# A change to a kernel

A Trainium2 kernel in Tile for eight cores. Each change is traced through the code before it is run; then its result is given, and at the end why.

## The inputs

From the reference program:

~~~python
kernel_name = 'mk_sandwich_d1_jaxref_r4_623ace'
~~~

The reference program's inputs, by name, type and shape, before any split over the cores:

~~~text
L0_attn_x: bfloat16 [2, 2048, 256]
L0_attn_ln1_g: bfloat16 [256]
L0_attn_ln1_b: bfloat16 [256]
L0_attn_ln2_g: bfloat16 [256]
L0_attn_ln2_b: bfloat16 [256]
L0_attn_time_decay: bfloat16 [256]
L0_attn_time_first: bfloat16 [256]
L0_attn_time_mix_k: bfloat16 [256]
L0_attn_time_mix_v: bfloat16 [256]
L0_attn_time_mix_r: bfloat16 [256]
L0_attn_att_Wk: bfloat16 [256, 256]
L0_attn_att_Wv: bfloat16 [256, 256]
L0_attn_att_Wr: bfloat16 [256, 256]
L0_attn_att_Wo: bfloat16 [256, 256]
L0_attn_cm_k: bfloat16 [256]
L0_attn_cm_r: bfloat16 [256]
L0_attn_ffn_Wk: bfloat16 [1024, 256]
L0_attn_ffn_Wr: bfloat16 [256, 256]
L0_attn_ffn_Wv: bfloat16 [256, 1024]
L0_ffn_ln1_g: bfloat16 [256]
L0_ffn_ln1_b: bfloat16 [256]
L0_ffn_ln2_g: bfloat16 [256]
L0_ffn_ln2_b: bfloat16 [256]
L0_ffn_Wq: bfloat16 [256, 256]
L0_ffn_Wk: bfloat16 [256, 256]
L0_ffn_Wv: bfloat16 [256, 256]
L0_ffn_Wo: bfloat16 [256, 256]
L0_ffn_Wg: bfloat16 [256, 8]
L0_ffn_W1: bfloat16 [8, 256, 1024]
L0_ffn_b1: bfloat16 [8, 1024]
L0_ffn_W2: bfloat16 [8, 1024, 256]
L0_ffn_b2: bfloat16 [8, 256]
~~~

## The kernel

This version passes the check below. Parts that the changes do not touch are left out, as marked.

~~~python
import contextlib
import math
import ml_dtypes
import numpy as np
from concourse import bass, mybir
F = mybir.dt.float32
HB = mybir.dt.bfloat16
FH = mybir.dt.float16
AF = mybir.ActivationFunctionType
ALU = mybir.AluOpType
AX = mybir.AxisListType
PSUM = bass.MemoryType.PSUM
EPS = 1e-5
GAMMA = 3.4
L_LO, L_HI = 1e-28, 1e30
NEG = -1e38
LS, LS_LN = 2.0 ** -40, -40 * math.log(2.0)
def input_shard_spec():
    return {}
def _tables():
    tab = np.zeros((8, 26), np.float32)
    for pid in range(8):
# ... lines 23 to 32 left out
def kernel(tc, ins, outs):
    nc = tc.nc
    out = outs[0]
    A = lambda n: ins["L0_attn_" + n]
    B = lambda n: ins["L0_ffn_" + n]
    ALL = [list(range(8))]
    V, S, G, T, SY = nc.vector, nc.scalar, nc.gpsimd, nc.tensor, nc.sync
# ... lines 40 to 51 left out
    with tc.tile_pool(name="cp", bufs=1) as cp, contextlib.ExitStack() as _stk:
        astk = contextlib.ExitStack()
        ap = astk.enter_context(tc.tile_pool(name="ap", bufs=1))
        xf = A("x")[:, :, :].rearrange("b t c -> (b t) c")
        def wload(name, src, eng, rows, pool=cp):
            t = pool.tile([128, rows // 128, src.shape[1]], HB, name=name)
            eng.dma_start(out=t[:], in_=src[:, :].rearrange("(n p) c -> p n c", p=128))
            return t
        identb = cp.tile([128, 128], HB, name="identb")
        S.dma_start(out=identb[:], in_=c_eyeb[:, :])
# ... lines 62 to 65 left out
        xo = cp.tile([128, 4, 256], HB, name="xo")
        xh = cp.tile([2, 256], HB, name="xh")
# ... lines 68 to 72 left out
        tab = cp.tile([128, 26], F, name="tab")
        perm = cp.tile([2, 2], HB, name="perm")
        SY.dma_start(out=perm[:], in_=c_perm[:, :])
        SY.dma_start(out=tab[:], in_=c_tab[bass.ds(pid, 1), :].to_broadcast([128, 26]))
        prow = cp.tile([7, 256], HB, name="prow")
        prow2 = cp.tile([8, 256], HB, name="prow2")
# ... lines 79 to 86 left out
        iota = ap.tile([128, 513], F, name="iota")
# ... lines 88 to 91 left out
        fv_r = wload("fv_r", A("ffn_Wv"), SY, 256, ap)
        ind8t = cp.tile([128, 32], HB, name="ind8t")
        SY.dma_start(out=ind8t[:], in_=c_ind8[:, :])
        floor = cp.tile([64, 1], F, name="floor")
# ... lines 96 to 98 left out
        wv = wload("wv", B("Wv"), SY, 256)
        wo = wload("wo", B("Wo"), SY, 256)
        wg = wload("wg", B("Wg"), SY, 256)
        b1r = cp.tile([64, 128], HB, name="b1r")
        SY.dma_start(out=b1r[:], in_=B("b1")[:, :].rearrange("e (n f) -> (e n) f", f=128))
        b2t = cp.tile([8, 256], HB, name="b2t")
        SY.dma_start(out=b2t[:], in_=B("b2")[:, :])
        y = cp.tile([128, 4, 256], F, name="y")
        z0 = cp.tile([128, 4, 256], F, name="z0")
        hmask, hneg = tab[:, 24:25], tab[:, 25:26]
        def bn(pool, src, n, P=128, tag=""):
            mv = pool.tile([P, n, 2], F, name="mv" + tag)
            for i in range(n):
                st = pool.tile([P, 6], F, name="st" + tag, bufs=4)
                V.bn_stats(st[:], src(i))
                V.bn_aggr(mv[:, i, :], st[:])
            return mv
        def rstd(pool, mv, n, scale, bias, P=128, tag=""):
            r = pool.tile([P, n], F, name="rs" + tag)
            S.activation(r[:], mv[:, :, 1], AF.Ln, scale=scale, bias=bcol(bias)[:P, :])
            S.activation(r[:], r[:], AF.Exp, scale=-0.5)
            return r
        bc = {}
        def bcol(v):
            if v not in bc:
                t = cp.tile([128, 1], F, name="bc%d" % len(bc))
                V.memset(t[:], v)
                bc[v] = t
            return bc[v]
# ... lines 128 to 134 left out
        onesb = cp.tile([128, 128], HB, name="onesb")
        V.memset(onesb[:], 1.0)
        Kt = cp.tile([128, 8, 512], FH, name="Kt")
        Qt = cp.tile([128, 8, 512], FH, name="Qt")
        wz = ap.tile([128, 512], HB, name="wz")
        V.memset(wz[:], 0.0)
        Va = cp.tile([128, 8, 4, 2, 32], FH, name="Va")
# ... lines 142 to 146 left out
        with astk, tc.tile_pool(name="aps", bufs=1, space=PSUM) as pp:
            def tp():
                return pp.tile([128, 2, 512], FH, name="tp", bufs=2)
            def mm():
                return pp.tile([128, 512], F, name="mm", bufs=4)
            identh = cp.tile([128, 128], FH, name="identh")
# ... lines 153 to 158 left out
            def parts(mvx, sx, n, P, tag):
                nm = ap.tile([P, n], F, name="nm" + tag)
                V.scalar_tensor_tensor(nm[:], mvx[:, :, 0], -1.0, sx[:], op0=ALU.mult, op1=ALU.mult)
                res = []
                for q, src in enumerate((sx, nm)):
                    hb = ap.tile([P, n], HB, name="hb%d%s" % (q, tag))
                    lo = ap.tile([P, n], F, name="lo%d%s" % (q, tag))
                    V.tensor_copy(hb[:], src[:])
                    V.tensor_sub(lo[:], src[:], hb[:])
                    res += [src, lo]
                return res
            pk = parts(mv, s2, 4, 128, "a")
            pkh = parts(mvh, s2h, 1, 2, "h")
            dg = ap.tile([128, 4, 4, 128], HB, name="dg")
# ... lines 173 to 175 left out
            dgh = ap.tile([2, 4, 2], HB, name="dgh")
            for q in range(4):
                V.tensor_scalar(dgh[:, q, :], perm[:], pkh[q][:, 0:1], None, op0=ALU.mult)
            ptp = pp.tile([128, 2, 16], HB, name="sm", bufs=1)
            for ct in range(2):
                T.transpose(ptp[:, ct, 0:7], prow[:, ct * 128:(ct + 1) * 128], identb[:7, :7])
            pT = cp.tile([128, 2, 16], F, name="pT")
            pT2 = cp.tile([128, 2, 8], F, name="pT2")
            V.tensor_copy(pT[:, :, 0:7], ptp[:, :, 0:7])
            par = lambda i, ct: pT[:, ct, i:i + 1] if i < 7 else pT2[:, ct, i - 7:i - 6]
            wdec = cp.tile([128, 2], F, name="wdec")
            S.activation(wdec[:], pT[:, :, 5], AF.Exp)
            V.tensor_scalar(wdec[:], wdec[:], -1.0, None, op0=ALU.mult)
            C1, C2 = 25.0, 55.0
            uc = cp.tile([128, 2], F, name="uc")
            V.tensor_scalar(uc[:], pT[:, :, 6], C1, None, op0=ALU.add)
            zps = [mm(), mm()]
            zph = pp.tile([128, 2, 2], F, name="sm", bufs=1)
            for ct in range(2):
                cs_ = slice(ct * 128, (ct + 1) * 128)
                for i in range(4):
                    for q in range(4):
                        T.matmul(zps[ct][:, i * 128:(i + 1) * 128], lhsT=xo[:, i, cs_] if q < 2 else onesb[:], rhs=dg[:, i, q, :],
                                 start=q == 0, stop=q == 3)
                for q in range(4):
                    T.matmul(zph[:, ct, :], lhsT=xh[:, cs_] if q < 2 else onesb[0:2, :], rhs=dgh[:, q, :], start=q == 0, stop=q == 3)
            iw = ap.tile([128, 2, 513], F, name="iw")
            for ot in range(2):
                S.activation(iw[:, ot], iota[:], AF.Copy, scale=wdec[:, ot:ot + 1])
            def wT(dst_fn, src, nrow, ncol):
                for ct in range(ncol):
                    for r0 in range(0, nrow, 4):
                        n = min(4, nrow - r0)
                        t = pp.tile([128, 512], HB, name="tw", bufs=2, tag="tp")
                        for r in range(n):
                            T.transpose(t[:, r * 128:(r + 1) * 128], src[:, r0 + r, ct * 128:(ct + 1) * 128], identb[:])
                        dst_fn(ct, r0 * 128, n * 128, t)
            wT3 = ap.tile([128, 3, 2, 256], HB, name="wT3")
            for j, wr_ in enumerate((wk_r, wv_r, wr_r)):
                wT(lambda ct, o, n, t, j=j: S.copy(wT3[:, j, ct, :], t[:, :256]), wr_, 2, 2)
            xaT = ap.tile([128, 2, 514], F, name="xaT")
            for ct in range(2):
                V.tensor_scalar(xaT[:, ct, 0:2], zph[:, ct, :], par(0, ct), par(1, ct), op0=ALU.mult, op1=ALU.add)
            V.tensor_scalar(xaT[:, :, 0:2], xaT[:, :, 0:2], hmask, None, op0=ALU.mult)
            S.activation(xaT[:, 0, 2:514], zps[0][:], AF.Identity, scale=par(0, 0), bias=par(1, 0))
            V.tensor_scalar(xaT[:, 1, 2:514], zps[1][:], par(0, 1), par(1, 1), op0=ALU.mult, op1=ALU.add)
            df = ap.tile([128, 2, 513], F, name="df")
            x32 = ap.tile([128, 2, 2, 513], F, name="x32")
            xhi = ap.tile([128, 3, 2, 513], FH, name="xhi")
            xlo = ap.tile([128, 2, 2, 513], FH, name="xlo")
# ... lines 226 to 232 left out
            kS = ap.tile([128, 2, 513], F, name="kS")
            vS = ap.tile([128, 2, 513], F, name="vS")
            er = ap.tile([128, 2, 513], F, name="er")
            psh = pp.tile([128, 6], F, name="sm", bufs=1)
# ... lines 237 to 260 left out
            wps = pp.tile([128, 512], F, name="wps", bufs=1)
            for _ in range(30):
                T.matmul(wps[:], lhsT=wz[:, 0:128], rhs=wz[:], start=True, stop=True)
            st = ap.tile([128, 3, 2, 513], F, name="st")
# ... lines 265 to 271 left out
            e1 = ap.tile([128, 2, 511], F, name="e1")
            e2 = ap.tile([128, 2, 511], F, name="e2")
            e2v = ap.tile([128, 2, 511], F, name="e2v")
# ... lines 275 to 285 left out
            sm = ap.tile([128, 3, 2], F, name="smr")
            V.tensor_copy(sm[:], st[:, :, :, 512])
            sall = ap.tile([128, 8, 3, 2], F, name="sall")
# ... lines 289 to 292 left out
            m1 = ap.tile([128, 2, 513], F, name="m1")
            E2 = ap.tile([128, 2, 513], F, name="E2")
# ... lines 295 to 306 left out
            cw = ap.tile([128, 2, 8], F, name="cw")
            for ot in range(2):
                V.scalar_tensor_tensor(cw[:, ot, :], tab[:, 0:8], wdec[:, ot:ot + 1], tab[:, 16:24], op0=ALU.mult, op1=ALU.add)
            pall = ap.tile([128, 2, 8], F, name="pall")
            V.tensor_add(pall[:], cw[:], sall[:, :, 2, :].rearrange("p r o -> p o r"))
            pm = ap.tile([128, 2], F, name="pm")
# ... lines 313 to 319 left out
            ab = ap.tile([128, 2, 2], F, name="ab")
            V.tensor_mul(pall[:], pall[:], tab[:, 8:16].unsqueeze(1).to_broadcast([128, 2, 8]))
            for s_ in range(2):
                abx = ap.tile([128, 2, 8], F, name="abx", bufs=2)
                V.tensor_mul(abx[:], pall[:], sall[:, :, s_, :].rearrange("p r o -> p o r"))
                V.reduce_sum(ab[:, s_, :], abx[:], axis=AX.X)
            rw = ap.tile([128, 2, 513], FH, name="rw")
            for ot in range(2):
                V.scalar_tensor_tensor(d1[:, ot], E[:, ot], ab[:, 1, ot:ot + 1], d1[:, ot], op0=ALU.mult, op1=ALU.add)
                S.activation(d1[:, ot], d1[:, ot], AF.Ln, scale=LS, bias=bcol(LS)[:, :])
                V.scalar_tensor_tensor(n1[:, ot], E[:, ot], ab[:, 0, ot:ot + 1], n1[:, ot], op0=ALU.mult, op1=ALU.add)
                V.tensor_add(d1[:, ot], d1[:, ot], er[:, ot])
                S.activation(d1[:, ot], d1[:, ot], AF.Exp, scale=-1.0, bias=bcol(LS_LN)[:, :])
                V.tensor_mul(rw[:, ot], n1[:, ot], d1[:, ot])
            ptp2 = pp.tile([128, 2, 8], HB, name="sm", bufs=1)
            for ct in range(2):
                T.transpose(ptp2[:, ct, :], prow2[:, ct * 128:(ct + 1) * 128], identb[:8, :8])
            V.tensor_copy(pT2[:], ptp2[:])
            V.tensor_copy(identh[:], identb[:])
            b1p = pp.tile([128, 64], HB, name="tw", bufs=2, tag="tp")
            T.transpose(b1p[:], b1r[:], identb[:64, :64])
            b1T = cp.tile([128, 64], F, name="b1T")
            V.tensor_copy(b1T[:], b1p[:])
            woT = ap.tile([128, 2, 256], HB, name="woT")
            wT(lambda ct, o, n, t: S.copy(woT[:, ct, o:o + n], t[:, :n]), wo_r, 2, 2)
            fkT = ap.tile([128, 2, 1024], HB, name="fkT")
            wT(lambda ct, o, n, t: S.mul(fkT[:, ct, o:o + n], t[:, :n], 0.0625), fk_r, 8, 2)
            frT = ap.tile([128, 2, 256], HB, name="frT")
            wT(lambda ct, o, n, t: S.copy(frT[:, ct, o:o + n], t[:, :n]), fr_r, 2, 2)
            fvT = ap.tile([128, 8, 256], HB, name="fvT")
            c256 = ap.tile([128, 1], F, name="c256")
            V.tensor_scalar(c256[:], ab[:, 0, 0:1], 0.0, 256.0, op0=ALU.mult, op1=ALU.add)
            wT(lambda ct, o, n, t: S.activation(fvT[:, ct, o:o + n], t[:, :n], AF.Copy, scale=c256[:, :]), fv_r, 2, 8)
            x0 = y
            x0h = ap.tile([2, 256], F, name="x0h")
            nm1 = ap.tile([128, 4], F, name="nm1")
            nm1h = ap.tile([2, 1], F, name="nm1h")
# ... lines 357 to 360 left out
            x0b = ap.tile([128, 2, 4, 256], FH, name="x0b")
            G.tensor_copy(x0b[:, 0], x0[:])
            G.tensor_sub(x0b[:, 1], x0[:], x0b[:, 0])
            G.tensor_scalar(x0h[:], xh[:], s1h[:], nm1h[:], op0=ALU.mult, op1=ALU.add)
            x1 = z0
            x1h = ap.tile([1, 256], F, name="x1h")
            psx = mm()
            for ot in range(2):
                T.matmul(psx[0:1, :256], lhsT=rw[:, ot, 0:1], rhs=woT[:, ot, :], start=ot == 0, stop=ot == 1)
            V.tensor_add(x1h[:], psx[0:1, :256], x0h[0:1, :])
            xps = []
            for i in range(4):
                ps = mm()
                for q in range(2):
                    T.matmul(ps[:, :256], lhsT=identh[:], rhs=x0b[:, q, i, :], start=q == 0, stop=False)
                for ot in range(2):
                    T.matmul(ps[:, :256], lhsT=rw[:, ot, 1 + i * 128:1 + (i + 1) * 128], rhs=woT[:, ot, :], start=False, stop=ot == 1)
                xps.append(ps)
            mv2h = bn(ap, lambda i: x1h[:, :], 1, P=1, tag="h")
            mv2 = bn(ap, lambda i: xps[i][:, :256], 4, tag="a")
            t2h = rstd(ap, mv2h, 1, 1.0, EPS, P=1, tag="h2")
            t2 = rstd(ap, mv2, 4, 1.0, EPS, tag="a2")
            nm2 = ap.tile([128, 4], F, name="nm2")
            V.scalar_tensor_tensor(nm2[:], mv2[:, :, 0], -1.0, t2[:], op0=ALU.mult, op1=ALU.mult)
            z2 = ap.tile([128, 4, 256], FH, name="zz")
            z2h = ap.tile([1, 256], FH, name="z2h")
            V.tensor_scalar(z2h[:], x1h[:], mv2h[:, 0, 0:1], t2h[:], op0=ALU.subtract, op1=ALU.mult)
            for i in range(4):
                if i % 2:
                    V.tensor_scalar(z2[:, i, :], xps[i][:, :256], t2[:, i:i + 1], nm2[:, i:i + 1], op0=ALU.mult, op1=ALU.add)
                else:
                    S.activation(z2[:, i, :], xps[i][:, :256], AF.Identity, scale=t2[:, i:i + 1], bias=nm2[:, i:i + 1])
            for i in range(4):
                S.copy(x1[:, i, :], xps[i][:, :256])
            xcT = ap.tile([128, 2, 513], FH, name="xcT")
            zt = tp()
            zth = pp.tile([128, 2, 2], FH, name="sm", bufs=1)
            for ct in range(2):
                T.transpose(zth[:, ct, 0:1], z2h[:, ct * 128:(ct + 1) * 128], identh[0:1, 0:1])
                for i in range(4):
                    T.transpose(zt[:, ct, i * 128:(i + 1) * 128], z2[:, i, ct * 128:(ct + 1) * 128], identh[:])
            for ct in range(2):
                V.tensor_scalar(xcT[:, ct, 0:1], zth[:, ct, 0:1], par(7, ct), par(8, ct), op0=ALU.mult, op1=ALU.add)
                if ct:
                    V.tensor_scalar(xcT[:, ct, 1:513], zt[:, ct, :], par(7, ct), par(8, ct), op0=ALU.mult, op1=ALU.add)
                else:
                    S.activation(xcT[:, ct, 1:513], zt[:, ct, :], AF.Identity, scale=par(7, ct), bias=par(8, ct))
            V.tensor_scalar(xcT[:, :, 0:1], xcT[:, :, 0:1], hmask, None, op0=ALU.mult)
            df2 = ap.tile([128, 2, 512], FH, name="df2")
            xk2 = ap.tile([128, 2, 512], FH, name="xk2")
            xr2 = ap.tile([128, 2, 512], FH, name="xr2")
            xr32 = iw[:, :, 0:512]
            for ct in range(2):
                V.tensor_sub(df2[:, ct], xcT[:, ct, 1:513], xcT[:, ct, 0:512])
                V.scalar_tensor_tensor(xk2[:, ct], df2[:, ct], par(9, ct), xcT[:, ct, 0:512], op0=ALU.mult, op1=ALU.add)
            for ct in range(2):
                G.tensor_scalar(xr32[:, ct], df2[:, ct], par(10, ct), 0.0, op0=ALU.mult, op1=ALU.add)
                G.tensor_add(xr2[:, ct], xr32[:, ct], xcT[:, ct, 0:512])
            kk = ap.tile([128, 8, 512], FH, name="kk")
            for h in range(8):
                ps = mm()
                for ct in range(2):
                    T.matmul(ps[:], lhsT=fkT[:, ct, h * 128:(h + 1) * 128], rhs=xk2[:, ct, :], start=ct == 0, stop=ct == 1)
                rl = ap.tile([128, 512], F, name="rl", bufs=3)
                S.activation(rl[:], ps[:], AF.Relu)
                if h % 2:
                    S.activation(kk[:, h, :], rl[:], AF.Square)
                else:
                    V.tensor_mul(kk[:, h, :], rl[:], ps[:])
            sg = ap.tile([128, 4, 256], F, name="sg")
            for i in range(4):
                ps = mm()
                for ct in range(2):
                    T.matmul(ps[:, :256], lhsT=xr2[:, ct, i * 128:(i + 1) * 128], rhs=frT[:, ct, :], start=ct == 0, stop=ct == 1)
                V.tensor_scalar(sg[:, i, :], ps[:, :256], -40.0, None, op0=ALU.max)
                S.activation(sg[:, i, :], sg[:, i, :], AF.Exp, scale=-1.0)
                S.activation(sg[:, i, :], sg[:, i, :], AF.Ln, bias=bcol(1.0)[:, :])
                S.activation(sg[:, i, :], sg[:, i, :], AF.Exp, scale=-1.0)
            x2 = x32[:].rearrange("p a b c -> p (a b c)")[:, 0:1024].rearrange("p (i c) -> p i c", i=4)
            for i in range(4):
                ps = mm()
                for h in range(8):
                    T.matmul(ps[:, :256], lhsT=kk[:, h, i * 128:(i + 1) * 128], rhs=fvT[:, h, :], start=h == 0, stop=h == 7)
                V.tensor_mul(x2[:, i, :], ps[:, :256], sg[:, i, :])
                V.tensor_add(x2[:, i, :], x2[:, i, :], x1[:, i, :])
            def rsm(mvx, i, scale, bias, tag):
                r = ap.tile([128, 2, 2], F, name="rm" + tag, bufs=2)
                S.activation(r[:, 0], mvx[:, i:i + 2, 1], AF.Ln, scale=scale, bias=bcol(bias)[:, :])
                S.activation(r[:, 0], r[:, 0], AF.Exp, scale=-0.5)
                V.scalar_tensor_tensor(r[:, 1], mvx[:, i:i + 2, 0], -1.0, r[:, 0], op0=ALU.mult, op1=ALU.mult)
                return r
            z4 = ap.tile([128, 4, 256], FH, name="zz")
            mv3 = ap.tile([128, 4, 2], F, name="mv3")
            mv4 = ap.tile([128, 4, 2], F, name="mv4")
            zt = tp()
            for i in range(0, 4, 2):
                for k in (i, i + 1):
                    bst = ap.tile([128, 6], F, name="bst", bufs=4)
                    V.bn_stats(bst[:], x2[:, k, :])
                    V.bn_aggr(mv3[:, k, :], bst[:])
                r = rsm(mv3, i, 1.0, EPS, "3")
                for k in (i, i + 1):
                    S.activation(x2[:, k, :], x2[:, k, :], AF.Identity, scale=r[:, 0, k - i:k - i + 1], bias=r[:, 1, k - i:k - i + 1])
                    V.tensor_add(y[:, k, :], x2[:, k, :], xo[:, k, :])
                    bst = ap.tile([128, 6], F, name="bst", bufs=4)
                    V.bn_stats(bst[:], y[:, k, :])
                    V.bn_aggr(mv4[:, k, :], bst[:])
                r = rsm(mv4, i, 1 + EPS, E1, "4")
                for k in (i, i + 1):
                    S.activation(z4[:, k, :], y[:, k, :], AF.Identity, scale=r[:, 0, k - i:k - i + 1], bias=r[:, 1, k - i:k - i + 1])
                for k in (i, i + 1):
                    for ct in range(2):
                        T.transpose(zt[:, ct, k * 128:(k + 1) * 128], z4[:, k, ct * 128:(ct + 1) * 128], identh[:])
                if i == 0:
                    for _ in range(10):
                        T.matmul(wps[:], lhsT=identh[:], rhs=z4[:, 0:2, :], start=True, stop=True)
                r = rsm(mv4, i, 1.0, EPS, "5")
                for k in (i, i + 1):
                    G.tensor_scalar(z0[:, k, :], y[:, k, :], r[:, 0, k - i:k - i + 1], r[:, 1, k - i:k - i + 1], op0=ALU.mult, op1=ALU.add)
            wkg = ap.tile([128, 2, 256], FH, name="wkg")
            for ct in range(2):
                G.tensor_scalar(wkg[:, ct, :], wk[:, ct, :], par(11, ct), 0.0, op0=ALU.mult, op1=ALU.add)
            zT = ap.tile([128, 2, 512], FH, name="zT")
            hT = ap.tile([128, 2, 512], FH, name="hT")
            for ct in range(2):
                S.copy(zT[:, ct, :], zt[:, ct, :])
                V.tensor_scalar(hT[:, ct, :], zt[:, ct, :], par(11, ct), par(12, ct), op0=ALU.mult, op1=ALU.add)
            ks = ap.tile([128, 2, 512], FH, name="ks")
            qs = ap.tile([128, 2, 512], FH, name="qs")
            sqk = ap.tile([128, 2, 512], HB, name="sqk")
            sqq = ap.tile([128, 2, 512], HB, name="sqq")
            vs = ap.tile([128, 8, 4, 32], FH, name="vs")
            sak = ap.tile([128, 2], F, name="sak")
            sakb = ap.tile([128, 2], HB, name="sakb")
            for hl in range(2):
                ps = mm()
                for ct in range(2):
                    T.matmul(ps[:], lhsT=wkg[:, ct, hl * 128:(hl + 1) * 128], rhs=zT[:, ct, :], start=ct == 0, stop=ct == 1)
                V.tensor_copy(ks[:, hl, :], ps[:])
                S.activation(sqk[:, hl, :], ps[:], AF.Square, accum_out=sak[:, hl:hl + 1])
            for hl in range(2):
                ps = mm()
                for ct in range(2):
                    T.matmul(ps[:], lhsT=wq[:, ct, hl * 128:(hl + 1) * 128], rhs=hT[:, ct, :], start=ct == 0, stop=ct == 1)
                V.tensor_scalar(qs[:, hl, :], ps[:], 0.25, None, op0=ALU.mult)
                S.activation(sqq[:, hl, :], ps[:], AF.Square, scale=0.25)
            for i in range(4):
                ps = mm()
                for ct in range(2):
                    T.matmul(ps[:, :256], lhsT=hT[:, ct, i * 128:(i + 1) * 128], rhs=wv[:, ct, :], start=ct == 0, stop=ct == 1)
                src = ps[:, :256].rearrange("p (h s d) -> p s h d", h=2, s=8)
                V.tensor_copy(vs[:, :, i, :].rearrange("p s (h d) -> p s h d", h=2), src)
            nk = ap.tile([64, 1], F, name="nk")
            cs = ap.tile([64, 512], F, name="cs")
            csh = ap.tile([64, 512], FH, name="csh")
            V.tensor_copy(sakb[:], sak[:])
            psn = pp.tile([128, 2], F, name="sm", bufs=1)
            ps = mm()
            for hl in range(2):
                o = slice(32 * hl, 32 * hl + 32)
                T.matmul(psn[o, 0:1], lhsT=ind8t[:], rhs=sakb[:, hl:hl + 1], start=True, stop=True)
            V.tensor_scalar(nk[:], psn[0:64, 0:1], GAMMA * GAMMA / (512.0 * 16.0), None, op0=ALU.mult)
            for hl in range(2):
                o = slice(32 * hl, 32 * hl + 32)
                T.matmul(ps[o, :], lhsT=ind8t[:], rhs=sqq[:, hl, :], start=True, stop=True)
            S.activation(cs[:], ps[0:64, :], AF.Ln, scale=nk[:], bias=bcol(1e-12)[0:64, :])
            S.activation(csh[:], cs[:], AF.Exp, scale=0.5)
            Vr = cp.tile([128, 8, 4, 32], FH, name="Vr")
            with tc.collective(replica_groups=ALL, shared_outs=[Kt[:], Qt[:], Vr[:]], sems=3) as cc:
                def send(dst, row, n, src, sem):
                    for hl in range(2):
                        for base in (0, 64):
                            o = base + 32 * hl + row
                            cc.remote_dma_broadcast_einops(dst[o:o + n], src[:, hl, :], remote_sem=cc.sems[sem],
                                                           rearrange="R (S d) t -> S d R t", sizes=dict(d=n))
                send(Kt, 0, 16, ks, 0)
                send(Qt, 0, 16, qs, 1)
                for hl in range(2):
                    for base in (0, 64):
                        o = base + 32 * hl + 16
                        cc.remote_dma_broadcast_einops(Qt[o:o + 1], csh[32 * hl:32 * hl + 8], remote_sem=cc.sems[1],
                                                       rearrange="R (S d) t -> S d R t", sizes=dict(d=1))
                cc.remote_dma_broadcast_einops(Vr[:], vs[:], remote_sem=cc.sems[2], rearrange="R p S i c -> S p R i c")
                cc.wait_inc(cc.sems[0], 64, acquire=[Kt[:]])
                cc.wait_inc(cc.sems[1], 128, acquire=[Qt[:]])
                cc.wait_inc(cc.sems[2], 16, acquire=[Vr[:]])
        wp = _stk.enter_context(tc.tile_pool(name="wp", bufs=1))
        w1 = wp.tile([128, 8, 2, 1024], HB, name="w1")
        w2 = wp.tile([128, 8, 8, 256], HB, name="w2")
# ... lines 550 to 553 left out
        onesh = wp.tile([128, 1], FH, name="onesh")
        V.memset(onesh[:], 1.0)
        of = out[:, :, :].rearrange("b t c -> (b t) c")
        def attend(bp, good):
            pools = []
            def ms(dt=F):
                return pools[-1].tile([128, 512], dt, name="ms" if dt == F else "mh", bufs=2 if len(pools) == 1 else 8, tag="ms")
            def warm():
                for _ in range(2 if len(pools) == 1 else 0):
                    T.matmul(ms()[:], lhsT=w1[:, 0, 0, 0:128], rhs=w1[:, 0, 0, 0:512], start=True, stop=True)
            def rsq(mv, tag):
                v = bp.tile([128, 3], F, name="rv" + tag, bufs=2)
                iy = bp.tile([128, 1], mybir.dt.int32, name="ri" + tag, bufs=2)
# ... lines 567 to 570 left out
                r = bp.tile([128, 1], F, name="rr" + tag, bufs=2)
# ... lines 572 to 577 left out
            class Q:
                def __init__(q, rd, acc):
                    q.rd, q.last, q.yp = rd, rd == 3, {}
                    ac = bp.tile([64, 8, 128], F, name="ac", bufs=2)
# ... lines 582 to 584 left out
                    q.cl = cl = bp.tile([128, 2, 2, 128], F, name="cl", bufs=2)
# ... lines 586 to 592 left out
                def norm(q):
                    rc = bp.tile([128, 2, 128], F, name="rc", bufs=2)
                    V.reciprocal(rc[:], q.cl[:, 1])
                    q.cn = bp.tile([128, 2, 128], FH, name="cn", bufs=2)
                    V.tensor_mul(q.cn[:], q.cl[:, 0], rc[:])
                def proj(q):
                    q.xb = bp.tile([128, 256], F, name="xb", bufs=2)
                    ps = ms()
                    for hl in range(2):
                        T.matmul(ps[:, :256], lhsT=q.cn[:, hl, :], rhs=wo[:, hl, :], start=hl == 0, stop=hl == 1)
                    V.tensor_add(q.xb[:], ps[:, :256], z0[:, q.rd, :])
                    mv = bn(bp, lambda i: q.xb[:], 1, tag="e")
                    t6 = rsq(mv, "e")
                    q.z5 = bp.tile([128, 256], FH, name="z5", bufs=2)
                    V.tensor_scalar(q.z5[:], q.xb[:], mv[:, 0, 0:1], t6[:], op0=ALU.subtract, op1=ALU.mult)
                def tr(q):
                    zt = ms(FH)
                    q.xt = bp.tile([128, 2, 128], FH, name="xt", bufs=2)
                    for ct in range(2):
                        T.transpose(zt[:, ct * 128:(ct + 1) * 128], q.z5[:, ct * 128:(ct + 1) * 128], identh[:])
                    if q.last:
                        qs_[2].down_add(0)
                    for ct in range(2):
                        V.tensor_scalar(q.xt[:, ct, :], zt[:, ct * 128:(ct + 1) * 128], par(13, ct), par(14, ct), op0=ALU.mult, op1=ALU.add)
                    q.hp = bp.tile([128, 64, 128], FH, name="hp", bufs=2)
                    q.h1 = q.hp
                def route(q):
# ... lines 620 to 622 left out
                    q.lgs = bp.tile([128, 8], F, name="lgs", bufs=2)
                    q.srt = bp.tile([128, 8], F, name="srt", bufs=2)
                    q.wt = bp.tile([128, 8], F, name="wt", bufs=2)
                    hs = bp.tile([128, 1], F, name="hs", bufs=2)
# ... lines 627 to 631 left out
                def weights(q):
                    S.activation(q.wt[:], q.wt[:], AF.Tanh)
                    V.tensor_scalar(q.wt[:], q.wt[:], 0.5, 0.5, op0=ALU.mult, op1=ALU.add)
                    V.scalar_tensor_tensor(q.wt[:], q.lgs[:], q.srt[:, 1:2], q.wt[:], op0=ALU.is_ge, op1=ALU.mult)
                    q.wth = bp.tile([128, 8], FH, name="wth", bufs=2)
                    V.tensor_copy(q.wth[:], q.wt[:])
                def up(q, f4, direct=False):
# ... lines 639 to 651 left out
                    if f4 == 6 and good is not None:
                        gd = bp.tile([128, 2, 128], F, name="gd", bufs=2)
                        V.tensor_scalar(gd[:], q.cl[:, 1], L_LO, None, op0=ALU.is_gt)
                        V.scalar_tensor_tensor(gd[:], q.cl[:, 1], L_HI, gd[:], op0=ALU.is_le, op1=ALU.mult, accum_out=good[:, q.rd:q.rd + 1])
                def bias_w(q):
                    wtT = ms(FH)
                    T.transpose(wtT[0:8, 0:128], q.wth[:], identh[:])
                    q.wts = bp.tile([8, 128], FH, name="wts", bufs=2)
                    V.tensor_copy(q.wts[:], wtT[0:8, 0:128])
                def bias(q):
                    yp = ms()
                    T.matmul(yp[:, :256], lhsT=q.wts[:], rhs=b2t[:], start=True, stop=True)
                    V.tensor_add(q.xb[:], yp[:, :256], q.xb[:])
                def gelu(q, o, n):
                    S.activation(q.h1[:, o:o + n, :], q.hp[:, o:o + n, :], AF.Gelu_apprx_tanh)
                def down_mm(q, e):
                    q.yp[e] = ms()
                    for f in range(8):
                        T.matmul(q.yp[e][:, :256], lhsT=q.h1[:, 8 * e + f, :], rhs=w2[:, e, f, :], start=f == 0, stop=f == 7)
                def down_add(q, e):
                    V.scalar_tensor_tensor(q.xb[:], q.yp.pop(e)[:, :256], q.wt[:, e:e + 1], q.xb[:], op0=ALU.mult, op1=ALU.add)
                def down(q, e):
                    q.down_mm(e)
                    q.down_add(e)
                def fin(q):
                    mv = bn(bp, lambda i: q.xb[:], 1, tag="f")
                    t7 = rstd(bp, mv, 1, 1.0, EPS, tag="f") if q.last else rsq(mv, "f")
                    ob = bp.tile([128, 256], HB, name="ob", bufs=2)
                    V.tensor_scalar(q.xb[:], q.xb[:], mv[:, 0, 0:1], t7[:], op0=ALU.subtract, op1=ALU.mult)
                    V.tensor_add(ob[:], q.xb[:], y[:, q.rd, :])
                    oall = bp.tile([128, 8, 256], HB, name="oall", bufs=2)
# ... lines 683 to 726 left out
            def busy(n):
                for _ in range(n):
                    T.matmul(ms()[:, :256], lhsT=w1[:, 0, 0, 0:128], rhs=w1[:, 0, 0, 0:256], start=True, stop=True)
            def tail():
# ... lines 731 to 767 left out
                if good is not None:
                    gh = bp.tile([128, 32], FH, name="gh")
                    V.tensor_copy(gh[:], goods[:].rearrange("p r s -> p (r s)"))
                while dn:
                    if len(dn) == 2 and good is not None:
                        gp = ms()
                        T.matmul(gp[0:1, 0:32], lhsT=onesh[:], rhs=gh[:], start=True, stop=True)
                        gs = bp.tile([1, 1], F, name="gs")
# ... lines 776 to 786 left out
            def av(upto):
                while len(pend) >= 4 and pend[3][0] < upto:
                    for _, (rd, kt, b, hl), p in [pend.pop(0) for _ in range(4)]:
                        if (kt, b, hl) == (0, 0, 0):
                            accs[rd] = pp.tile([128, 512], F, name="acc", bufs=1)
                        j = 32 * (2 * b + hl)
                        T.matmul(accs[rd][j:j + 32, :], lhsT=Va[:, 4 * b + kt // 4, kt % 4, hl, :], rhs=p,
                                 start=kt == 0, stop=kt == 15)
                    if kt == 15:
                        t_ = post(rd, accs[rd])
                        bg.append([next(t_, None), t_])
            order_ = {mybir.EngineType.PE, mybir.EngineType.Activation}
            with tc.manual_schedule(engines=order_), contextlib.ExitStack() as pstk:
                pp = pstk.enter_context(tc.tile_pool(name="tps", bufs=1, space=PSUM))
                pools.append(pp)
                tc.keep_in_program_order(S.preload_act_table_set("exp_and_others"))
                for n, g in enumerate(groups):
                    nb = 2 if n % 2 else 3
                    sp = pp.tile([128, nb, 512], F, name="spB" if n % 2 else "spA", bufs=1)
# ... lines 806 to 815 left out
                    pt = bp.tile([128, 3, 512], HB, name="pt", bufs=5)
# ... lines 817 to 825 left out
                pools.append(pstk.enter_context(tc.tile_pool(name="eps", bufs=1, space=PSUM)))
                with tc.manual_schedule(engines={mybir.EngineType.DVE}):
                    tail()
        good = wp.tile([128, 4], F, name="good")
        goods = wp.tile([128, 8, 4], F, name="goods")
        flag = wp.tile([1, 1], mybir.dt.int32, name="flag")
        with tc.tile_pool(name="tp", bufs=1) as bp:
            attend(bp, good)
        bad = nc.values_load(flag[0:1, 0:1], min_val=0, max_val=1)
        with tc.If(bad != 0):
            with tc.tile_pool(name="fb", bufs=1) as fb, tc.tile_pool(name="fbs", bufs=1, space=PSUM) as fp:
                mx = fb.tile([128, 4, 16], F, name="mx")
                for c in range(4):
                    b, j = c // 2, 32 * c
                    for qt in range(16):
                        sc = fp.tile([128, 4, 512], F, name="sc", bufs=1)
# ... lines 842 to 845 left out
                mh = fb.tile([128, 64], FH, name="mh")
                V.tensor_copy(mh[:], mx[:].rearrange("p c q -> p (c q)"))
                mp = fp.tile([64, 128], FH, name="mp", bufs=1)
                T.transpose(mp[:], mh[:], identh[:])
                mt = fb.tile([64, 128], FH, name="mt")
# ... lines 851 to 853 left out
            with tc.tile_pool(name="tp2", bufs=1) as bp:
                attend(bp, None)
~~~

## The check

Each version is built for the chip and then run in the instruction-level simulator with its race detector on. The run must end, and the outputs must be finite and agree with the reference within bounds. A version can fail by a data race, a semaphore race, a deadlock, NaN or inf, wrong values, a read of memory that it has not written, or a refusal by the build. The simulator fills memory that was never written with NaN and refuses most reads of bytes that still belong to an earlier tile. Tile gives a tile its slot at its first write; tiles of one tag take their slots in the order in which the code first writes them, while other ready work may be reordered; a deadlock over slots is found when the kernel is built.

## Change 1, to the kernel above

~~~diff
--- before.py
+++ after.py
@@ -204,9 +204,9 @@
                 S.activation(iw[:, ot], iota[:], AF.Copy, scale=wdec[:, ot:ot + 1])
             def wT(dst_fn, src, nrow, ncol):
                 for ct in range(ncol):
-                    for r0 in range(0, nrow, 4):
-                        n = min(4, nrow - r0)
-                        t = pp.tile([128, 512], HB, name="tw", bufs=2, tag="tp")
+                    for r0 in range(0, nrow, 8):
+                        n = min(8, nrow - r0)
+                        t = pp.tile([128, 1024], HB, name="tw", bufs=2, tag="tp")
                         for r in range(n):
                             T.transpose(t[:, r * 128:(r + 1) * 128], src[:, r0 + r, ct * 128:(ct + 1) * 128], identb[:])
                         dst_fn(ct, r0 * 128, n * 128, t)
@@ -336,6 +336,12 @@
                 T.transpose(ptp2[:, ct, :], prow2[:, ct * 128:(ct + 1) * 128], identb[:8, :8])
             V.tensor_copy(pT2[:], ptp2[:])
             V.tensor_copy(identh[:], identb[:])
+            cf = ap.tile([128, 4, 2, 2], F, name="cf")
+            for m in range(2):
+                V.tensor_mul(cf[:, 0, m], pT2[:, :, 2 + m], pT2[:, :, 0])
+                V.tensor_sub(cf[:, 1, m], pT2[:, :, 0], cf[:, 0, m])
+                V.tensor_scalar(cf[:, 2, m], pT2[:, :, 2 + m], -1.0, 1.0, op0=ALU.mult, op1=ALU.add)
+                V.tensor_mul(cf[:, 3, m], pT2[:, :, 2 + m], pT2[:, :, 1])
             b1p = pp.tile([128, 64], HB, name="tw", bufs=2, tag="tp")
             T.transpose(b1p[:], b1r[:], identb[:64, :64])
             b1T = cp.tile([128, 64], F, name="b1T")
@@ -347,9 +353,13 @@
             frT = ap.tile([128, 2, 256], HB, name="frT")
             wT(lambda ct, o, n, t: S.copy(frT[:, ct, o:o + n], t[:, :n]), fr_r, 2, 2)
             fvT = ap.tile([128, 8, 256], HB, name="fvT")
-            c256 = ap.tile([128, 1], F, name="c256")
-            V.tensor_scalar(c256[:], ab[:, 0, 0:1], 0.0, 256.0, op0=ALU.mult, op1=ALU.add)
-            wT(lambda ct, o, n, t: S.activation(fvT[:, ct, o:o + n], t[:, :n], AF.Copy, scale=c256[:, :]), fv_r, 2, 8)
+            for c0 in range(0, 8, 4):
+                t = pp.tile([128, 4, 256], HB, name="tv", bufs=1, tag="wps")
+                for ct in range(4):
+                    for r in range(2):
+                        T.transpose(t[:, ct, r * 128:(r + 1) * 128], fv_r[:, r, (c0 + ct) * 128:(c0 + ct + 1) * 128], identb[:])
+                S.mul(fvT[:, c0:c0 + 4, :], t[:], 256.0)
+            wps = pp.tile([128, 512], F, name="wps", bufs=1)
             x0 = y
             x0h = ap.tile([2, 256], F, name="x0h")
             nm1 = ap.tile([128, 4], F, name="nm1")
@@ -376,104 +386,113 @@
                 for ot in range(2):
                     T.matmul(ps[:, :256], lhsT=rw[:, ot, 1 + i * 128:1 + (i + 1) * 128], rhs=woT[:, ot, :], start=False, stop=ot == 1)
                 xps.append(ps)
+            def rsm(mvx, i, scale, bias, tag):
+                r = ap.tile([128, 2, 2], F, name="rm" + tag, bufs=2)
+                S.activation(r[:, 0], mvx[:, i:i + 2, 1], AF.Ln, scale=scale, bias=bcol(bias)[:, :])
+                S.activation(r[:, 0], r[:, 0], AF.Exp, scale=-0.5)
+                V.scalar_tensor_tensor(r[:, 1], mvx[:, i:i + 2, 0], -1.0, r[:, 0], op0=ALU.mult, op1=ALU.mult)
+                return r
             mv2h = bn(ap, lambda i: x1h[:, :], 1, P=1, tag="h")
-            mv2 = bn(ap, lambda i: xps[i][:, :256], 4, tag="a")
             t2h = rstd(ap, mv2h, 1, 1.0, EPS, P=1, tag="h2")
-            t2 = rstd(ap, mv2, 4, 1.0, EPS, tag="a2")
-            nm2 = ap.tile([128, 4], F, name="nm2")
-            V.scalar_tensor_tensor(nm2[:], mv2[:, :, 0], -1.0, t2[:], op0=ALU.mult, op1=ALU.mult)
             z2 = ap.tile([128, 4, 256], FH, name="zz")
             z2h = ap.tile([1, 256], FH, name="z2h")
+            mv2 = ap.tile([128, 4, 2], F, name="mv2")
             V.tensor_scalar(z2h[:], x1h[:], mv2h[:, 0, 0:1], t2h[:], op0=ALU.subtract, op1=ALU.mult)
-            for i in range(4):
-                if i % 2:
-                    V.tensor_scalar(z2[:, i, :], xps[i][:, :256], t2[:, i:i + 1], nm2[:, i:i + 1], op0=ALU.mult, op1=ALU.add)
-                else:
-                    S.activation(z2[:, i, :], xps[i][:, :256], AF.Identity, scale=t2[:, i:i + 1], bias=nm2[:, i:i + 1])
+            def stats(dst, src):
+                bst = ap.tile([128, 6], F, name="bst", bufs=4)
+                V.bn_stats(bst[:], src)
+                V.bn_aggr(dst, bst[:])
+            zts = [tp()[:, 0, :], tp()[:, 0, :]]
+            zth = pp.tile([128, 2, 2], FH, name="sm", bufs=1)
+            for i in range(0, 4, 2):
+                for k in (i, i + 1):
+                    stats(mv2[:, k, :], xps[k][:, :256])
+                r = rsm(mv2, i, 1.0, EPS, "2")
+                S.activation(z2[:, i, :], xps[i][:, :256], AF.Identity, scale=r[:, 0, 0:1], bias=r[:, 1, 0:1])
+                V.tensor_scalar(z2[:, i + 1, :], xps[i + 1][:, :256], r[:, 0, 1:2], r[:, 1, 1:2], op0=ALU.mult, op1=ALU.add)
+                for k in (i, i + 1):
+                    for ct in range(2):
+                        T.transpose(zts[ct][:, k * 128:(k + 1) * 128], z2[:, k, ct * 128:(ct + 1) * 128], identh[:])
+                if i == 0:
+                    for ct in range(2):
+                        T.transpose(zth[:, ct, 0:1], z2h[:, ct * 128:(ct + 1) * 128], identh[0:1, 0:1])
+                    for _ in range(6):
+                        T.matmul(wps[:], lhsT=identh[:], rhs=z2[:, 0:2, :], start=True, stop=True)
+            xch = ap.tile([128, 2], F, name="xch")
+            mixb = ap.tile([128, 2, 2, 512], FH, name="mixb")
+            mixed = ap.tile([128, 2, 2, 512], FH, name="mixed")
+            for ct in range(2):
+                V.tensor_scalar(xch[:, ct:ct + 1], zth[:, ct, 0:1], par(7, ct), par(8, ct), op0=ALU.mult, op1=ALU.add)
+            V.tensor_scalar(xch[:], xch[:], hmask, None, op0=ALU.mult)
+            for m in range(2):
+                for ct in range(2):
+                    V.tensor_scalar(mixb[:, m, ct, 0:1], xch[:, ct:ct + 1], cf[:, 2, m, ct:ct + 1], cf[:, 3, m, ct:ct + 1],
+                                    op0=ALU.mult, op1=ALU.add)
+                    S.activation(mixb[:, m, ct, 1:512], zts[ct][:, 0:511], AF.Identity, scale=cf[:, 1, m, ct:ct + 1], bias=par(8, ct))
+                    V.scalar_tensor_tensor(mixed[:, m, ct], zts[ct], cf[:, 0, m, ct:ct + 1], mixb[:, m, ct], op0=ALU.mult, op1=ALU.add)
+            xk2, xr2 = mixed[:, 0], mixed[:, 1]
             for i in range(4):
                 S.copy(x1[:, i, :], xps[i][:, :256])
-            xcT = ap.tile([128, 2, 513], FH, name="xcT")
-            zt = tp()
-            zth = pp.tile([128, 2, 2], FH, name="sm", bufs=1)
-            for ct in range(2):
-                T.transpose(zth[:, ct, 0:1], z2h[:, ct * 128:(ct + 1) * 128], identh[0:1, 0:1])
-                for i in range(4):
-                    T.transpose(zt[:, ct, i * 128:(i + 1) * 128], z2[:, i, ct * 128:(ct + 1) * 128], identh[:])
-            for ct in range(2):
-                V.tensor_scalar(xcT[:, ct, 0:1], zth[:, ct, 0:1], par(7, ct), par(8, ct), op0=ALU.mult, op1=ALU.add)
-                if ct:
-                    V.tensor_scalar(xcT[:, ct, 1:513], zt[:, ct, :], par(7, ct), par(8, ct), op0=ALU.mult, op1=ALU.add)
-                else:
-                    S.activation(xcT[:, ct, 1:513], zt[:, ct, :], AF.Identity, scale=par(7, ct), bias=par(8, ct))
-            V.tensor_scalar(xcT[:, :, 0:1], xcT[:, :, 0:1], hmask, None, op0=ALU.mult)
-            df2 = ap.tile([128, 2, 512], FH, name="df2")
-            xk2 = ap.tile([128, 2, 512], FH, name="xk2")
-            xr2 = ap.tile([128, 2, 512], FH, name="xr2")
-            xr32 = iw[:, :, 0:512]
-            for ct in range(2):
-                V.tensor_sub(df2[:, ct], xcT[:, ct, 1:513], xcT[:, ct, 0:512])
-                V.scalar_tensor_tensor(xk2[:, ct], df2[:, ct], par(9, ct), xcT[:, ct, 0:512], op0=ALU.mult, op1=ALU.add)
-            for ct in range(2):
-                G.tensor_scalar(xr32[:, ct], df2[:, ct], par(10, ct), 0.0, op0=ALU.mult, op1=ALU.add)
-                G.tensor_add(xr2[:, ct], xr32[:, ct], xcT[:, ct, 0:512])
+            for _ in range(6):
+                T.matmul(wps[:], lhsT=identh[:], rhs=mixb[:, 0, 1, :], start=True, stop=True)
             kk = ap.tile([128, 8, 512], FH, name="kk")
             for h in range(8):
                 ps = mm()
                 for ct in range(2):
                     T.matmul(ps[:], lhsT=fkT[:, ct, h * 128:(h + 1) * 128], rhs=xk2[:, ct, :], start=ct == 0, stop=ct == 1)
                 rl = ap.tile([128, 512], F, name="rl", bufs=3)
-                S.activation(rl[:], ps[:], AF.Relu)
-                if h % 2:
+                if h == 4:
+                    V.tensor_scalar(rl[:], ps[:], 0.0, None, op0=ALU.max)
+                else:
+                    S.activation(rl[:], ps[:], AF.Relu)
+                if h in (3, 6):
                     S.activation(kk[:, h, :], rl[:], AF.Square)
                 else:
                     V.tensor_mul(kk[:, h, :], rl[:], ps[:])
             sg = ap.tile([128, 4, 256], F, name="sg")
-            for i in range(4):
+            for i in range(0, 4, 2):
                 ps = mm()
-                for ct in range(2):
-                    T.matmul(ps[:, :256], lhsT=xr2[:, ct, i * 128:(i + 1) * 128], rhs=frT[:, ct, :], start=ct == 0, stop=ct == 1)
-                V.tensor_scalar(sg[:, i, :], ps[:, :256], -40.0, None, op0=ALU.max)
-                S.activation(sg[:, i, :], sg[:, i, :], AF.Exp, scale=-1.0)
-                S.activation(sg[:, i, :], sg[:, i, :], AF.Ln, bias=bcol(1.0)[:, :])
-                S.activation(sg[:, i, :], sg[:, i, :], AF.Exp, scale=-1.0)
+                for k in (i, i + 1):
+                    for ct in range(2):
+                        T.matmul(ps[:, (k - i) * 256:(k - i + 1) * 256], lhsT=xr2[:, ct, k * 128:(k + 1) * 128], rhs=frT[:, ct, :], start=ct == 0, stop=ct == 1)
+                sp = sg[:, i:i + 2, :]
+                V.tensor_scalar(sp, ps[:].rearrange("p (k c) -> p k c", k=2), -40.0, None, op0=ALU.max)
+                S.activation(sp, sp, AF.Exp, scale=-1.0)
+                S.activation(sp, sp, AF.Ln, bias=bcol(1.0)[:, :])
+                S.activation(sp, sp, AF.Exp, scale=-1.0)
             x2 = x32[:].rearrange("p a b c -> p (a b c)")[:, 0:1024].rearrange("p (i c) -> p i c", i=4)
-            for i in range(4):
-                ps = mm()
-                for h in range(8):
-                    T.matmul(ps[:, :256], lhsT=kk[:, h, i * 128:(i + 1) * 128], rhs=fvT[:, h, :], start=h == 0, stop=h == 7)
-                V.tensor_mul(x2[:, i, :], ps[:, :256], sg[:, i, :])
-                V.tensor_add(x2[:, i, :], x2[:, i, :], x1[:, i, :])
-            def rsm(mvx, i, scale, bias, tag):
-                r = ap.tile([128, 2, 2], F, name="rm" + tag, bufs=2)
-                S.activation(r[:, 0], mvx[:, i:i + 2, 1], AF.Ln, scale=scale, bias=bcol(bias)[:, :])
-                S.activation(r[:, 0], r[:, 0], AF.Exp, scale=-0.5)
-                V.scalar_tensor_tensor(r[:, 1], mvx[:, i:i + 2, 0], -1.0, r[:, 0], op0=ALU.mult, op1=ALU.mult)
-                return r
             z4 = ap.tile([128, 4, 256], FH, name="zz")
             mv3 = ap.tile([128, 4, 2], F, name="mv3")
             mv4 = ap.tile([128, 4, 2], F, name="mv4")
-            zt = tp()
-            for i in range(0, 4, 2):
+            zts = [tp()[:, 0, :], tp()[:, 0, :]]
+            def y1(i):
                 for k in (i, i + 1):
-                    bst = ap.tile([128, 6], F, name="bst", bufs=4)
-                    V.bn_stats(bst[:], x2[:, k, :])
-                    V.bn_aggr(mv3[:, k, :], bst[:])
+                    ps = mm()
+                    for h in range(8):
+                        T.matmul(ps[:, :256], lhsT=kk[:, h, k * 128:(k + 1) * 128], rhs=fvT[:, h, :], start=h == 0, stop=h == 7)
+                    V.tensor_mul(x2[:, k, :], ps[:, :256], sg[:, k, :])
+                    V.tensor_add(x2[:, k, :], x2[:, k, :], x1[:, k, :])
+                    stats(mv3[:, k, :], x2[:, k, :])
                 r = rsm(mv3, i, 1.0, EPS, "3")
                 for k in (i, i + 1):
                     S.activation(x2[:, k, :], x2[:, k, :], AF.Identity, scale=r[:, 0, k - i:k - i + 1], bias=r[:, 1, k - i:k - i + 1])
+            def y2(i):
+                for k in (i, i + 1):
                     V.tensor_add(y[:, k, :], x2[:, k, :], xo[:, k, :])
-                    bst = ap.tile([128, 6], F, name="bst", bufs=4)
-                    V.bn_stats(bst[:], y[:, k, :])
-                    V.bn_aggr(mv4[:, k, :], bst[:])
+                    stats(mv4[:, k, :], y[:, k, :])
                 r = rsm(mv4, i, 1 + EPS, E1, "4")
                 for k in (i, i + 1):
                     S.activation(z4[:, k, :], y[:, k, :], AF.Identity, scale=r[:, 0, k - i:k - i + 1], bias=r[:, 1, k - i:k - i + 1])
                 for k in (i, i + 1):
                     for ct in range(2):
-                        T.transpose(zt[:, ct, k * 128:(k + 1) * 128], z4[:, k, ct * 128:(ct + 1) * 128], identh[:])
-                if i == 0:
-                    for _ in range(10):
-                        T.matmul(wps[:], lhsT=identh[:], rhs=z4[:, 0:2, :], start=True, stop=True)
+                        T.transpose(zts[ct][:, k * 128:(k + 1) * 128], z4[:, k, ct * 128:(ct + 1) * 128], identh[:])
+            y1(0)
+            y1(2)
+            y2(0)
+            for _ in range(8):
+                T.matmul(wps[:], lhsT=identh[:], rhs=z4[:, 0:2, :], start=True, stop=True)
+            y2(2)
+            for i in range(0, 4, 2):
                 r = rsm(mv4, i, 1.0, EPS, "5")
                 for k in (i, i + 1):
                     G.tensor_scalar(z0[:, k, :], y[:, k, :], r[:, 0, k - i:k - i + 1], r[:, 1, k - i:k - i + 1], op0=ALU.mult, op1=ALU.add)
@@ -483,8 +502,8 @@
             zT = ap.tile([128, 2, 512], FH, name="zT")
             hT = ap.tile([128, 2, 512], FH, name="hT")
             for ct in range(2):
-                S.copy(zT[:, ct, :], zt[:, ct, :])
-                V.tensor_scalar(hT[:, ct, :], zt[:, ct, :], par(11, ct), par(12, ct), op0=ALU.mult, op1=ALU.add)
+                S.copy(zT[:, ct, :], zts[ct])
+                V.tensor_scalar(hT[:, 1 - ct, :], zts[1 - ct], par(11, 1 - ct), par(12, 1 - ct), op0=ALU.mult, op1=ALU.add)
             ks = ap.tile([128, 2, 512], FH, name="ks")
             qs = ap.tile([128, 2, 512], FH, name="qs")
             sqk = ap.tile([128, 2, 512], HB, name="sqk")
@@ -497,19 +516,13 @@
                 for ct in range(2):
                     T.matmul(ps[:], lhsT=wkg[:, ct, hl * 128:(hl + 1) * 128], rhs=zT[:, ct, :], start=ct == 0, stop=ct == 1)
                 V.tensor_copy(ks[:, hl, :], ps[:])
-                S.activation(sqk[:, hl, :], ps[:], AF.Square, accum_out=sak[:, hl:hl + 1])
+                S.activation(sqk[:, hl, :], ks[:, hl, :], AF.Square, accum_out=sak[:, hl:hl + 1])
             for hl in range(2):
                 ps = mm()
                 for ct in range(2):
                     T.matmul(ps[:], lhsT=wq[:, ct, hl * 128:(hl + 1) * 128], rhs=hT[:, ct, :], start=ct == 0, stop=ct == 1)
                 V.tensor_scalar(qs[:, hl, :], ps[:], 0.25, None, op0=ALU.mult)
-                S.activation(sqq[:, hl, :], ps[:], AF.Square, scale=0.25)
-            for i in range(4):
-                ps = mm()
-                for ct in range(2):
-                    T.matmul(ps[:, :256], lhsT=hT[:, ct, i * 128:(i + 1) * 128], rhs=wv[:, ct, :], start=ct == 0, stop=ct == 1)
-                src = ps[:, :256].rearrange("p (h s d) -> p s h d", h=2, s=8)
-                V.tensor_copy(vs[:, :, i, :].rearrange("p s (h d) -> p s h d", h=2), src)
+                S.activation(sqq[:, hl, :], qs[:, hl, :], AF.Square)
             nk = ap.tile([64, 1], F, name="nk")
             cs = ap.tile([64, 512], F, name="cs")
             csh = ap.tile([64, 512], FH, name="csh")
@@ -525,6 +538,12 @@
                 T.matmul(ps[o, :], lhsT=ind8t[:], rhs=sqq[:, hl, :], start=True, stop=True)
             S.activation(cs[:], ps[0:64, :], AF.Ln, scale=nk[:], bias=bcol(1e-12)[0:64, :])
             S.activation(csh[:], cs[:], AF.Exp, scale=0.5)
+            for i in range(4):
+                ps = mm()
+                for ct in range(2):
+                    T.matmul(ps[:, :256], lhsT=hT[:, ct, i * 128:(i + 1) * 128], rhs=wv[:, ct, :], start=ct == 0, stop=ct == 1)
+                src = ps[:, :256].rearrange("p (h s d) -> p s h d", h=2, s=8)
+                V.tensor_copy(vs[:, :, i, :].rearrange("p s (h d) -> p s h d", h=2), src)
             Vr = cp.tile([128, 8, 4, 32], FH, name="Vr")
             with tc.collective(replica_groups=ALL, shared_outs=[Kt[:], Qt[:], Vr[:]], sems=3) as cc:
                 def send(dst, row, n, src, sem):
~~~

### Trace

1. The diff in order, without judgement.
 - `wT`: groups of 8 instead of 4; `tw` becomes `[128, 1024]` HB, tag `tp`.
 - New `cf` `[128,4,2,2]`, from `pT2`.
 - `fvT`: `c256` and `wT` go; two `tv` tiles on tag `wps`; then a second `wps` tile.
 - `rsm` moves up; `stats` is new; layer norm 2 runs in pairs; `zts` replaces `zt`; `zth` is kept.
 - `xch`, `mixb`, `mixed` replace `xcT`, `df2`, `xk2`, `xr2`, `xr32`.
 - `kk` has a new engine split; `sg` is done in pairs, two groups per bank.
 - `y1`/`y2` split the old pair loop, which held the `mv3` and `mv4` norms; G's `z0` writes come after.
 - `hT` order, the sources of `sqk` and `sqq`, and the place of the `vs` block change.

2. PSUM space in `aps`. Tag `tp`: `[128,2,512]` FH is 2048 B, `tw` is 1024 x 2 = 2048 B, so 2 slots give 2 banks. `mm` takes 4, `sm` 1, and `wps` 1 (512 x 4 = 2048 B; `tv` is 4 x 256 x 2 = 2048 B). The sum is 8 banks of 8, as before. No tile exceeds a bank.

3. `wT` with 8 rows. For `fk_r` (8, 2): `r0` = 0 only, n = 8, the transposes fill columns 0:128 to 896:1024, and `dst_fn(ct, 0, 1024, t)` writes `fkT[:, ct, 0:1024]`. With nrow 2, n = 2 and only 256 columns are written and read. Nothing unwritten is read.

4. Does the one-slot tag `wps` form a cycle? Order of first writes: old `wps` (30 matmuls), `tv` with c0=0, `tv` with c0=4, new `wps`. The old tile is not named after the rebinding, so no printed access to it follows `tv`. Each `tv` gets 8 transposes and then `S.mul(fvT[:, c0:c0 + 4, :], t[:], 256.0)`, after which it is free. New `wps` is first written by the six matmuls in layer norm 2, which need `z2` and hence `x1`; no `tv` needs those. No cycle is present.

5. Layout of `fvT`. Formerly `fvT[:, ct, r*128:...]` came from `fv_r[:, r, ct*128:...]` for ct 0..7. Now c0=0 gives 0..3 and c0=4 gives 4..7, the same r placement and the factor 256. `c256` was 0·ab+256, the same value; the dropped wait on `ab` guarded no `fvT` byte. Equal.

6. `cf` operands. `V.tensor_copy(pT2[:], ptp2[:])` stands directly above. `par(7..10)` are `pT2` columns 0..3. Thus cf0 = mu·g, cf1 = g − mu·g, cf2 = 1 − mu, cf3 = mu·b, with m=0 for par 9 and m=1 for par 10. Each slice is `[128,2]` on both sides, and every entry is written before `mixb`.

7. Does the new mix equal the old one? Old: xc[t-1] + mu(xc[t] − xc[t-1]), xc = g·z + b. Expanded: mu·g·z[t] + (1−mu)·g·z[t-1] + b. At t=1, `mixb[...,1]` = cf1·z[0] + b and `mixed` adds cf0·z[1]. At t=511, `zts[ct][:, 0:511]` supplies z[510]. At t=0, `mixb` = (1−mu)·xch + mu·b, plus mu·g·z[0]; `xch` is the masked affine halo, as the old column 0 was. The identity holds at both ends, and `hmask` keeps its place. The fp16 intermediate is as wide as the old `xcT`.

8. Is `zts` sound on slots and banks? The first pair takes both `tp` slots, written k=0 ct=0, then k=0 ct=1, matching creation order. Earlier `tp` tenants (`tw`, `b1p`) are drained by copies that need neither. The second pair is first written in `y2(0)`; the first pair's last readers are the `mixed` instructions, upstream of it through `kk`. Could VectorE and ScalarE read one bank together at `zts[ct]`? Both do read it, and the Trainium skill says reads against reads collide too; Tile serializes same-bank pairs of two engines within a tensor, so the order is supplied.

9. Transpose footprints. The Trainium skill says a 2-byte transpose writes in word pairs and zeroes the partner of an odd last element. `zth[:, ct, 0:1]` starts at element 0 or 2, word aligned; its partner is never read. The 128-wide pieces are even and aligned. Sound.

10. `mm` slots. `xps[0..3]` hold all four until `S.copy(x1[:, i, :], ...)`. Between their writes and those copies the new code calls no `mm()`; the fillers use `wps`. The next `mm()` is in `kk`, after the copies. The copies wait on the `xps` matmuls and on VectorE's reads of the same banks, none of which needs a later `mm()`. No slot wait closes on itself.

11. Fillers: six matmuls read `z2[:, 0:2, :]`, written by ScalarE (0) and VectorE (1) in the first pass; six read `mixb[:, 0, 1, :]`, where column 0 and 1:512 are written; eight read `z4[:, 0:2, :]` after `y2(0)`. All have 512 columns, all written.

12. Sigmoid bank: group k=i writes 0:256 with start then stop, then k=i+1 starts at 256:512. The second start clears bits but not data, and the first group has finished. The `p (k c)` view matches `sg[:, i:i+2, :]`. Finished sums survive.

13. `kk`: h=4 uses VectorE max, then `rl·ps` = relu². h=3 and 6 square `rl`; the others multiply. One PSUM operand per VectorE instruction. The new `scalar_tensor_tensor` also has one PSUM input, `zts[ct]`, and SBUF `mixb`; its pointer scalars are fp32.

14. Does `y1(2)` before `y2(0)` clobber shared bytes? `rm3`, two slots: one per call, consumed within it. `x2` rows 0,1 and 2,3 are disjoint. `z4` shares `zz` with `z2`; its first write waits for `z2`'s transposes and fillers, none of which needs `z4`. `mv4[:, i:i+2]` is complete before each `rsm`. `z0` is `x1`; G's writes come after the `x1` reads in both `y1` calls, with Tile tracking the overlap. `rsm(mv4, 0/2, "5")` reads complete statistics.

15. The end. `hT[:, 1 - ct]` covers 1 then 0; both slices exist before the matmuls. `ks` copies `ps`, so its square agrees to fp16 rounding; `qs` already holds 0.25·ps, so dropping the scale is right. The `vs` loop rebinds `ps` after `csh`'s source was consumed, and all four writes still precede the broadcast.

16. SBUF: added `mixb`+`mixed` 8192 B plus small tiles; removed 2052 + 3·2048 = 8196 B plus small tiles. Growth is about nil; the full total cannot be formed. Left-out lines such as 357 to 360 and `tail` are not guessed at; no printed line uses a removed name.

17. Weighing: no fault was found. The riskiest new access is the two engines' reading of `zts` for `mixb` and `mixed`, closed by Tile's same-bank ordering, with the algebra of step 7 behind the values. Next is the shared `wps` slot, closed by step 4. The forecast is a pass.

Verdict before the run: it passes the check (chance of passing: 88 in 100).

### Result

The version passed the check.

## Why change 1 passed

A near version was refused by the build:

~~~text
AssertionError: scalar_tensor_tensor: in0 and in1 cannot both be in PSUM; an instruction reads at most one non-scalar input from PSUM (copy one to SBUF first)
~~~

From that version to this one:

~~~diff
--- before.py
+++ after.py
@@ -441,10 +441,13 @@
                 for ct in range(2):
                     T.matmul(ps[:], lhsT=fkT[:, ct, h * 128:(h + 1) * 128], rhs=xk2[:, ct, :], start=ct == 0, stop=ct == 1)
-                if h in (1, 3, 6):
-                    rl = ap.tile([128, 512], F, name="rl", bufs=3)
+                rl = ap.tile([128, 512], F, name="rl", bufs=3)
+                if h == 4:
+                    V.tensor_scalar(rl[:], ps[:], 0.0, None, op0=ALU.max)
+                else:
                     S.activation(rl[:], ps[:], AF.Relu)
+                if h in (3, 6):
                     S.activation(kk[:, h, :], rl[:], AF.Square)
                 else:
-                    V.scalar_tensor_tensor(kk[:, h, :], ps[:], 0.0, ps[:], op0=ALU.max, op1=ALU.mult)
+                    V.tensor_mul(kk[:, h, :], rl[:], ps[:])
             sg = ap.tile([128, 4, 256], F, name="sg")
             for i in range(0, 4, 2):
~~~

The place most easily broken is the feed-forward loop over `h`, where relu squared is formed from a matmul result in `ps`, a PSUM tile from `mm()`. The near version did it in one VectorE instruction, `V.scalar_tensor_tensor(kk[:, h, :], ps[:], 0.0, ps[:], op0=ALU.max, op1=ALU.mult)`, for every `h` outside (1, 3, 6). Both tensor inputs are the same PSUM tile, and the build refused it: "in0 and in1 cannot both be in PSUM". The deciding rule stands in the message, and the Trainium skill's PSUM page agrees: a VectorE instruction may take at most one tensor input from PSUM; with two, the chip reads the second as zeros and reports no error.

This version writes `rl` in SBUF for all eight values of `h`, by `V.tensor_scalar(rl[:], ps[:], 0.0, None, op0=ALU.max)` at `h == 4` and by ScalarE's Relu otherwise. `V.tensor_mul(kk[:, h, :], rl[:], ps[:])` then has one SBUF and one PSUM input, and for h in (3, 6) Square reads `rl` alone. Because max(p,0)·p equals relu(p)², the values hold.

The other new two-tensor VectorE operation on PSUM, `mixed`, pairs `zts[ct]` with `mixb` in SBUF, so it keeps the same rule.

The trace in hindsight. The forecast was right. Step 13 decided it: "One PSUM operand per VectorE instruction", checked for `kk` and for the `mixed` instruction; that is the rule the near version broke. Recounted: 2 + 4 + 1 + 1 banks make 8; `mixb` and `mixed` are 4096 B each, 8192 B in all; the removed `xcT` is 2052 B and three 2048 B tiles bring it to 8196 B. No conclusion is false, but some details are. In step 4 the six fillers need `z2` and hence `xps`, not `x1`, which is copied from `xps` later in the code. In step 6 the `pT2` copy is not directly above `cf`: the `identh` copy stands between. In step 8 only the m=0 half of `mixed` lies upstream through `kk`; the m=1 half, `xr2`, does so through `sg`. Step 16 formed no SBUF total, because allocations are left out; the pass settles that it fits. Step 4 spoke only of printed accesses to the old `wps`; the successful build settles that slot order. The bank ordering in step 8 rests on Tile; chip behaviour was not run.

To carry over. When a change fuses or moves elementwise work on a matmul result to VectorE, count the tensor inputs that lie in PSUM for each branch of the loop: at most one is allowed, and the same tile named twice counts as two.
